# A change to a kernel

A Trainium2 kernel in Tile for eight cores. Each change is traced through the code before it is run; then its result is given, and at the end why.

## The inputs

From the reference program:

~~~python
kernel_name = 'mk_vit_tower_d1_tok_img2048_r4_a6f3b7'
~~~

The reference program's inputs, by name, type and shape, before any split over the cores:

~~~text
x: bfloat16 [16, 192, 64, 2]
L0_tok_log_dt: bfloat16 [192]
L0_tok_B_ri: bfloat16 [192, 64, 2]
L0_tok_inv_A_real: bfloat16 [192, 64]
L0_tok_A_imag: bfloat16 [192, 64]
L0_attn_weight_qkv: bfloat16 [3072, 512]
L0_attn_weight_proj: bfloat16 [512, 2048]
L0_ffn_router_weight: bfloat16 [64, 512]
L0_ffn_router_bias: bfloat16 [64]
L0_ffn_expert_bias: bfloat16 [64, 512]
~~~

## The kernel

This version passes the check below.

~~~python
import math
from contextlib import ExitStack
import ml_dtypes
import numpy as np
from concourse import mybir
from concourse.kernels.custom_comms.mesh import tile_mesh_alltoall_device, tile_mesh_allgather_device
F32 = mybir.dt.float32
I32 = mybir.dt.int32
I16 = mybir.dt.int16
BF16 = mybir.dt.bfloat16
ACT = mybir.ActivationFunctionType
ALU = mybir.AluOpType
AX = mybir.AxisListType
NCORE = 8
B, H, N, L = 16, 192, 64, 512
HL = H // NCORE
CB = B // NCORE
TOK = CB * H
NA = L // 128
NH, NKV, D = 16, 4, 128
E_ = 64
GROUPS = [list(range(8))]
TWO_PI = 2.0 * math.pi
SIN_SCALE = TWO_PI * (1.0 - 1e-6) / 65536.0
NEG = -1.0e30
EPS = 1e-5
def input_shard_spec():
    ax = ("core_a", "core_b", "hbm")
    return {
        "x": (None, ax, None, None),
        "L0_tok_log_dt": (ax,),
        "L0_tok_B_ri": (ax, None, None),
        "L0_tok_inv_A_real": (ax, None),
        "L0_tok_A_imag": (ax, None),
        "L0_attn_weight_qkv": (ax, None),
        "L0_attn_weight_proj": (None, ax),
    }
NW = HL * 128
NG = 2 * HL * NA
B1, B0 = 8, 16
HM = 16
NM = HM * (B1 + B0)
ND = (HL - HM) * 128
KF, KR = 100, 56
MAGIC = 12582912.0
MAGIC_TURN = MAGIC * 65536.0
def _tables():
    bf = ml_dtypes.bfloat16
    df = np.zeros((KF, NW + NG), np.float32)
    dr = np.zeros((KR, NM + NG + ND), np.float32)
    for h in range(HL):
        for piece in range(3):
            row = 32 * piece + h
            df[row, NG + h * 128 : NG + (h + 1) * 128] = np.arange(128) - 64
            for g in range(2):
                o = g * HL * NA + h * NA
                df[row, o : o + NA] = 128.0 * np.arange(NA) + 64
        for piece in range(2):
            row = 32 * piece + h
            if h < HM:
                dr[row, h * B1 : (h + 1) * B1] = B0 * np.arange(B1)
                o = HM * B1 + h * B0
                dr[row, o : o + B0] = np.arange(B0)
            else:
                o = NM + NG + (h - HM) * 128
                dr[row, o : o + 128] = np.arange(128)
            for g in range(2):
                o = g * HL * NA + h * NA
                dr[row, NM + o : NM + o + NA] = 128.0 * np.arange(NA)
    df[96, NG:] = 1.0
    df[97, : HL * NA] = 1.0
    df[98, HL * NA : NG] = 1.0
    df[99, NG:] = 1.0
    off = np.zeros((128, 128), np.float32)
    q = 16384.0
    off[96, 0::2] = q
    off[97, 0::2], off[97, 1::2] = q, -q
    off[98, :] = 2 * q
    off[99] = MAGIC
    swap = np.zeros((128, 128), np.float32)
    swap[np.arange(128), np.arange(128) ^ 1] = 1.0
    ident = np.eye(128, dtype=np.float32)
    i = np.arange(128)
    mask0 = np.where(i[None, :] <= i[:, None], 0.0, NEG)
    mask1 = np.where(np.arange(64)[None, :] <= (i % 64)[:, None], 0.0, NEG)
    consts = np.concatenate([ident, off, swap, mask0, mask1], axis=1)
    return df.astype(bf), dr.astype(bf), consts.astype(bf)
def kernel(tc, ins, outs):
    nc = tc.nc
    out = outs[0]
    df_np, dr_np, consts_np = _tables()
    df_d = nc.inline_tensor(df_np)
    dr_d = nc.inline_tensor(dr_np)
    consts_d = nc.inline_tensor(consts_np)
    x, log_dt, B_ri = ins["x"], ins["L0_tok_log_dt"], ins["L0_tok_B_ri"]
    invA, A_im = ins["L0_tok_inv_A_real"], ins["L0_tok_A_imag"]
    wqkv, wproj = ins["L0_attn_weight_qkv"], ins["L0_attn_weight_proj"]
    wr, rb, eb = ins["L0_ffn_router_weight"], ins["L0_ffn_router_bias"], ins["L0_ffn_expert_bias"]
    V, G, A, T = nc.vector, nc.gpsimd, nc.scalar, nc.tensor
    with ExitStack() as st:
        const = st.enter_context(tc.tile_pool(name="const", bufs=1))
        big = st.enter_context(tc.tile_pool(name="big", bufs=1))
        psum = st.enter_context(tc.psum_pool(name="psum", bufs=1))
        ssm_cm = tc.tile_pool(name="ssm", bufs=1)
        ssm = ssm_cm.__enter__()
        def ps(shape, dt, tag, name):
            return psum.tile(shape, dt, tag=tag, bufs={"q": 3, "s": 2, "t": 1, "o": 2}[tag], name=name)
        aim_b = ssm.tile([HL, N], BF16, name="aim_b")
        inv_b = ssm.tile([HL, N], BF16, name="inv_b")
        ldt_b = ssm.tile([HL, 1], BF16, name="ldt_b")
        bri = ssm.tile([HL, N, 2], BF16, name="bri")
        cst = const.tile([128, 576], BF16, name="cst")
        df = ssm.tile([KF, NW + NG], BF16, name="df")
        dr = ssm.tile([KR, NM + NG + ND], BF16, name="dr")
        xin = ssm.tile([128, 3, N * 2], BF16, name="xin")
        wq_nat = ssm.tile([128, 3, 512], BF16, name="wq_nat")
        wp_nat = const.tile([128, 4, 256], BF16, name="wp_nat")
        wr_nat = const.tile([E_, 512], BF16, name="wr_nat")
        rb_t = const.tile([1, E_], BF16, name="rb_t")
        eb_t = const.tile([E_ + 1, 512], BF16, name="eb_t")
        nc.sync.dma_start(out=inv_b[:], in_=invA[:, :])
        A.dma_start(out=ldt_b[:], in_=log_dt[:].unsqueeze(1))
        nc.sync.dma_start(out=aim_b[:], in_=A_im[:, :])
        A.dma_start(out=cst[:, 0:256], in_=consts_d[:, 0:256])
        nc.sync.dma_start(out=dr[:], in_=dr_d[:, :])
        A.dma_start(out=bri[:], in_=B_ri[:, :, :])
        nc.sync.dma_start(out=df[:, 0:1216], in_=df_d[:, 0:1216])
        nc.sync.dma_start(out=wq_nat[:], in_=wqkv[:, :].rearrange("(j p) f -> p j f", p=128))
        nc.sync.dma_start(
            out=xin[:],
            in_=x[:, :, :, :].rearrange("c h n r -> (c h) (n r)").rearrange("(j p) f -> p j f", p=128),
        )
        nc.sync.dma_start(out=df[:, 1216:], in_=df_d[:, 1216:])
        nc.sync.dma_start(out=cst[:, 256:], in_=consts_d[:, 256:])
        nc.sync.dma_start(out=wp_nat[:], in_=wproj[:, :].rearrange("(m p) e -> p m e", p=128))
        nc.sync.dma_start(out=wr_nat[:], in_=wr[:, :])
        nc.sync.dma_start(out=rb_t[:], in_=rb[:].unsqueeze(0))
        nc.sync.dma_start(out=eb_t[0:E_], in_=eb[:, :])
        ident = cst[:, 0:128]
        swap = cst[:, 256:384]
        mask0 = cst[:, 384:512]
        mask1 = cst[:, 512:576]
        epst = const.tile([128, 1], F32, name="epst")
        G.memset(epst[:], EPS)
        lr = ssm.tile([KR, 128], BF16, name="lr")
        G.memset(lr[:], 0.0)
        onesd = const.tile([128, 128], BF16, name="onesd")
        G.memset(onesd[:], 1.0 / L)
        ones = const.tile([1, 128], BF16, name="ones")
        G.memset(ones[:], 1.0)
        order = tc.manual_schedule(
            engines={mybir.EngineType.PE, mybir.EngineType.DVE, mybir.EngineType.Activation, mybir.EngineType.Pool}
        )
        order.__enter__()
        warm = ssm.tile([1, 1], F32, name="warm")
        A.activation(warm[:], epst[0:1], ACT.Exp)
        P2 = [HL, N, 2]
        def flat(t):
            return t.rearrange("h n r -> h (n r)")
        def two(ap):
            return ap.unsqueeze(2).broadcast_to(P2)
        dt = ssm.tile([HL, 1], F32, name="dt")
        A.activation(dt[:], ldt_b[:], ACT.Exp)
        eA = ssm.tile(P2, F32, name="eA")
        A.activation(eA[:], two(inv_b[:]), ACT.Exp)
        par = ssm.tile([HL, 5, N, 2], BF16, name="par")
        V.tensor_copy(par[:, 0], ldt_b[:].unsqueeze(2).broadcast_to(P2))
        V.tensor_copy(par[:, 1], two(inv_b[:]))
        V.tensor_copy(par[:, 2, :, 0], aim_b[:])
        V.tensor_scalar(par[:, 2, :, 1], aim_b[:], -1.0, None, op0=ALU.mult)
        lf = ssm.tile([128, 128], BF16, name="lf")
        V.tensor_copy(lf[:], cst[:, 128:256])
        f, fr, re = (ssm.tile(P2, F32, name=n) for n in ("f", "fr", "re"))
        V.tensor_scalar(re[:], eA[:], dt[:], -1.0, op0=ALU.mult, op1=ALU.mult)
        V.tensor_scalar(f[:], two(aim_b[:]), dt[:], 65536.0 / TWO_PI, op0=ALU.mult, op1=ALU.mult)
        rrem = ssm.tile(P2, F32, name="rrem")
        G.tensor_copy(lr[0:HL], flat(re[:]))
        G.tensor_tensor(flat(rrem[:]), flat(re[:]), lr[0:HL], op=ALU.subtract)
        G.tensor_copy(lr[32 : 32 + HL], flat(rrem[:]))
        G.tensor_copy(par[:, 3], two(bri[:, :, 0]))
        G.tensor_copy(par[:, 4, :, 0], bri[:, :, 1])
        G.tensor_scalar(par[:, 4, :, 1], bri[:, :, 1], -1.0, 1.0, op0=ALU.mult, op1=ALU.mult)
        V.tensor_scalar(fr[:], f[:], MAGIC_TURN, MAGIC_TURN, op0=ALU.add, op1=ALU.subtract)
        V.tensor_tensor(fr[:], f[:], fr[:], op=ALU.subtract)
        rem = fr
        for piece in range(3):
            view = lf[32 * piece : 32 * piece + HL, :]
            V.tensor_copy(view, flat(rem[:]))
            if piece < 2:
                nxt = ssm.tile(P2, F32, name=f"rem{piece}")
                V.tensor_tensor(flat(nxt[:]), flat(rem[:]), view, op=ALU.subtract)
                rem = nxt
        prT = ps([128, 5, HL], BF16, "o", "prT")
        for j in range(5):
            T.transpose(prT[:, j], flat(par[:, j]), ident[:HL, :HL])
        def small(name, k=1, dtp=F32):
            return ssm.tile([128, k, HL] if k > 1 else [128, HL], dtp, name=name)
        dtT, eAT, pT = small("dtT"), small("eAT"), small("pT", 3)
        A.activation(dtT[:], prT[:, 0], ACT.Exp)
        A.activation(eAT[:], prT[:, 1], ACT.Exp)
        V.tensor_copy(pT[:], prT[:, 2:5])
        aimT, bT = pT[:, 0], pT[:, 1:3]
        yi = small("yi", 2, I32)
        reT = small("reT")
        V.tensor_tensor(reT[:], eAT[:], dtT[:], op=ALU.mult)
        V.scalar_tensor_tensor(yi[:, 0], aimT, 65536.0 / TWO_PI, dtT[:], op0=ALU.mult, op1=ALU.mult)
        V.scalar_tensor_tensor(yi[:, 1], aimT, 32768.0 / TWO_PI, dtT[:], op0=ALU.mult, op1=ALU.mult)
        th = small("th")
        A.activation(th[:], reT[:], ACT.Tanh, scale=-0.5)
        den, a2 = small("den"), small("a2")
        G.tensor_tensor(den[:], eAT[:], eAT[:], op=ALU.mult)
        G.tensor_tensor(a2[:], aimT, aimT, op=ALU.mult)
        G.tensor_tensor(den[:], den[:], a2[:], op=ALU.add)
        mm = ssm.tile([128, NM], F32, name="mm")
        gmag = ssm.tile([128, NG], F32, name="gmag")
        mag = ssm.tile([128, HL, B1, B0], BF16, name="mag")
        magf = mag[:].rearrange("p h b c -> p (h b c)")
        for o, n, dst in (
            (0, NM, mm[:]),
            (NM, NG, gmag[:]),
            (NM + NG, 512, magf[:, HM * 128 : HM * 128 + 512]),
            (NM + NG + 512, 512, magf[:, HM * 128 + 512 :]),
        ):
            pr = ps([128, 512], F32, "q", "pr")
            T.matmul(pr[:, :n], lr[:], dr[:, o : o + n], start=True, stop=True)
            A.activation(dst, pr[:, :n], ACT.Exp)
        m1 = mm[:, 0 : HM * B1].rearrange("p (h b) -> p h b", h=HM)
        m0 = mm[:, HM * B1 :].rearrange("p (h b) -> p h b", h=HM)
        for i in range(4):
            hs = slice(4 * i, 4 * i + 4)
            G.tensor_tensor(
                mag[:, hs],
                m1[:, hs].unsqueeze(3).broadcast_to([128, 4, B1, B0]),
                m0[:, hs].unsqueeze(2).broadcast_to([128, 4, B1, B0]),
                op=ALU.mult,
            )
        def low16(ap):
            return ap.bitcast(I16)[..., ::2]
        sn = ssm.tile([128, NW], BF16, name="sn")
        wst = ssm.tile([128, NW], BF16, name="wst")
        def phase(o, n):
            pf = ps([128, 512], F32, "s", "pf")
            T.matmul(pf[:, :n], lf[0:KF, :], df[:, o : o + n], start=True, stop=True)
            return pf
        def sine(i):
            pf = phase(NG + i * 512, 512)
            A.activation(sn[:, i * 512 : (i + 1) * 512], low16(pf[:]), ACT.Sin, scale=SIN_SCALE)
        def weight(eng, i):
            s = slice(i * 512, (i + 1) * 512)
            eng.tensor_tensor(wst[:, s], magf[:, s], sn[:, s], op=ALU.mult)
        pfg = phase(0, NG)
        ti = ssm.tile([128, NG], I32, name="ti")
        V.tensor_copy(ti[:], pfg[:, :NG])
        A.preload_act_table(ACT.Sin)
        syh = small("syh", 2)
        A.activation(
            syh[:].rearrange("p k h -> p (k h)"),
            low16(yi[:].rearrange("p k h -> p (k h)")),
            ACT.Sin,
            scale=SIN_SCALE,
        )
        gsin = ssm.tile([128, NG], F32, name="gsin")
        A.activation(gsin[:], low16(ti[:]), ACT.Sin, scale=SIN_SCALE)
        sine(0)
        wq_mine = ssm.tile([128, NA, 384], BF16, name="wq_mine")
        for half in range(2):
            tp = ps([128, 2, 512], BF16, "t", "tp")
            for k in range(2):
                for j in range(3):
                    a = half * 2 + k
                    T.transpose(tp[:, k, j * 128 : (j + 1) * 128], wq_nat[:, j, a * 128 : (a + 1) * 128], ident)
            V.tensor_copy(wq_mine[:, half * 2 : half * 2 + 2], tp[:, :, 0:384])
        wqT = big.tile([128, NCORE, NA, 384], BF16, name="wqT")
        tile_mesh_allgather_device(
            tc,
            wqT[:].rearrange("p r a e -> p r (a e)"),
            wq_mine[:].rearrange("p a e -> p (a e)"),
            "R p f -> S p R f",
            replica_groups=GROUPS,
        )
        sine(1)
        cT = [ssm.tile([128, B, HL], BF16, name=f"cs{r}") for r in range(2)]
        ct = ps([128, 3, 128], BF16, "o", "ct")
        for j in range(3):
            T.transpose(ct[:, j, :], xin[:, j], ident)
        A.copy(cT[0][:].rearrange("p c h -> p (c h)"), ct[:].rearrange("p j q -> p (j q)"))
        weight(G, 0)
        weight(G, 1)
        ct1 = ps([128, B, HL], F32, "o", "ct1")
        T.matmul(ct1[:], swap, cT[0][:], start=True, stop=True)
        for i in range(2, 6):
            sine(i)
            if i == 3:
                A.copy(cT[1][:], ct1[:])
        A.preload_act_table_set("natural_log_exp_and_others")
        p, s2, t0 = small("p"), small("s2"), small("t0")
        sy, sh = syh[:, 0], syh[:, 1]
        V.tensor_scalar(p[:], th[:], 1.0, None, op0=ALU.add)
        V.scalar_tensor_tensor(den[:], th[:], 1.0, den[:], op0=ALU.subtract, op1=ALU.mult)
        V.reciprocal(den[:], den[:])
        def b2(ap):
            return ap.unsqueeze(1).broadcast_to([128, 2, HL])
        e1 = small("e1", 2)
        ma, mb, pp, bb, qq = small("ma", 2), small("mb", 2), small("pp", 2), small("bb", 2), small("qq", 2)
        V.scalar_tensor_tensor(bb[:], bT, 2.0, b2(den[:]), op0=ALU.mult, op1=ALU.mult)
        V.scalar_tensor_tensor(s2[:], sh, 2.0, sh, op0=ALU.mult, op1=ALU.mult)
        V.tensor_tensor(e1[:, 1], p[:], sy, op=ALU.mult)
        V.tensor_tensor(t0[:], s2[:], p[:], op=ALU.mult)
        gs = ssm.tile([128, 2, HL, NA], F32, name="gs")
        V.tensor_tensor(gs[:].rearrange("p g h a -> p (g h a)"), gmag[:], gsin[:], op=ALU.mult)
        V.scalar_tensor_tensor(e1[:, 0], th[:], 2.0, t0[:], op0=ALU.mult, op1=ALU.subtract)
        V.tensor_tensor(ma[:], e1[:], b2(eAT[:]), op=ALU.mult)
        V.tensor_tensor(mb[:], e1[:], b2(aimT), op=ALU.mult)
        V.tensor_tensor(pp[:, 0], ma[:, 0], mb[:, 1], op=ALU.subtract)
        V.tensor_tensor(pp[:, 1], mb[:, 0], ma[:, 1], op=ALU.add)
        V.tensor_tensor(ma[:], pp[:], b2(bb[:, 0]), op=ALU.mult)
        V.tensor_tensor(mb[:], pp[:], b2(bb[:, 1]), op=ALU.mult)
        V.tensor_tensor(qq[:, 0], ma[:, 0], mb[:, 1], op=ALU.subtract)
        V.tensor_tensor(qq[:, 1], mb[:, 0], ma[:, 1], op=ALU.add)
        xr = ssm.tile([128, 2, HL, NA], F32, name="xr")
        xi = ssm.tile([128, 2, HL, NA], F32, name="xi")
        g12 = ssm.tile([128, 2, HL, NA], F32, name="g12")
        for dst, k in ((xr, 0), (xi, 1)):
            V.tensor_tensor(
                dst[:],
                gs[:],
                qq[:, k].unsqueeze(1).unsqueeze(3).broadcast_to([128, 2, HL, NA]),
                op=ALU.mult,
            )
        V.tensor_tensor(g12[:, 0], xr[:, 0], xi[:, 1], op=ALU.add)
        V.tensor_tensor(g12[:, 1], xr[:, 1], xi[:, 0], op=ALU.subtract)
        u = ssm.tile([128, 2, HL, NA, B], BF16, name="u")
        def outer(eng, hg, r):
            hs = slice(hg * 8, hg * 8 + 8)
            cv = cT[r][:, :, hs].rearrange("p c h -> p h c").unsqueeze(2).broadcast_to([128, 8, NA, B])
            gv = g12[:, r, hs].unsqueeze(3).broadcast_to([128, 8, NA, B])
            eng.tensor_tensor(u[:, r, hs], cv, gv, op=ALU.mult)
        snd_h = big.tile([128, B, NA, HL], BF16, name="snd_h")
        snd_x = big.tile([128, B, NA, HL], BF16, name="snd_x")
        sq = ssm.tile([128, 3, B, NA, 8], BF16, name="sq")
        def ssm_heads(hg):
            kp = ps([128, 8, NA, B], F32, "o", "kp")
            for h8 in range(8):
                h = hg * 8 + h8
                for r in range(2):
                    T.matmul(
                        kp[:, h8].rearrange("p a c -> p (a c)"),
                        wst[:, h * 128 : (h + 1) * 128],
                        u[:, r, h].rearrange("p a c -> p (a c)"),
                        start=r == 0,
                        stop=r == 1,
                    )
            hv = snd_h[:, :, :, hg * 8 : hg * 8 + 8]
            A.copy(hv.rearrange("p c a h -> p a c h"), kp[:].rearrange("p h a c -> p a c h"))
            if hg < 2:
                A.activation(sq[:, hg].rearrange("p c a h -> p a c h"), kp[:].rearrange("p h a c -> p a c h"), ACT.Square)
            else:
                V.tensor_tensor(sq[:, hg], hv, hv, op=ALU.mult)
            return hv
        def norm_stats(hg, hv):
            stt = ps([128, 2, B, 8], F32, "q", "stt")
            for k, src in enumerate((hv, sq[:, hg])):
                for a in range(NA):
                    T.matmul(stt[:, k], onesd[:], src[:, :, a], start=a == 0, stop=a == NA - 1)
            m2, mub, var, rstd = (
                ssm.tile([128, B, 8], d, tag=n, bufs=2, name=n) for n, d in (("m2", F32), ("mub", BF16), ("var", F32), ("rstd", BF16))
            )
            A.activation(m2[:], stt[:, 0], ACT.Square)
            V.tensor_copy(mub[:], stt[:, 0])
            V.tensor_tensor(var[:], stt[:, 1], m2[:], op=ALU.subtract)
            A.activation(var[:], var[:], ACT.Ln, bias=epst[:])
            A.activation(rstd[:], var[:], ACT.Exp, scale=-0.5)
            xv = snd_x[:, :, :, hg * 8 : hg * 8 + 8]
            V.tensor_tensor(xv, hv, mub[:].unsqueeze(2).broadcast_to([128, B, NA, 8]), op=ALU.subtract)
            return xv, rstd
        def normalise(xv, rstd):
            V.tensor_tensor(xv, xv, rstd[:].unsqueeze(2).broadcast_to([128, B, NA, 8]), op=ALU.mult)
        outer(V, 0, 0)
        outer(G, 0, 1)
        outer(G, 2, 0)
        weight(V, 2)
        outer(V, 1, 0)
        outer(V, 1, 1)
        weight(V, 3)
        h0 = ssm_heads(0)
        outer(V, 2, 1)
        weight(V, 4)
        weight(V, 5)
        h1 = ssm_heads(1)
        n0 = norm_stats(0, h0)
        normalise(*n0)
        h2 = ssm_heads(2)
        n1 = norm_stats(1, h1)
        normalise(*n1)
        n2 = norm_stats(2, h2)
        normalise(*n2)
        G.memset(eb_t[E_ : E_ + 1], 1.0)
        zero = const.tile([128, 3 * E_], BF16, name="zero")
        G.memset(zero[:], 0.0)
        pb, p1s = [[], []], []
        for i in range(2):
            for c in range(CB):
                t = const.tile([128, 4, 64], BF16, name=f"pb{c}{i}")
                G.memset(t[:], 0.0)
                pb[c].append(t)
        for g in range(NKV):
            t = const.tile([128, 2, CB, 192], BF16, name=f"p1_{g}")
            G.memset(t[:, :, 1, 0:64], 0.0)
            p1s.append(t)
        rx = big.tile([128, NCORE, CB, NA, HL], BF16, name="rx")
        rh = big.tile([128, NCORE, CB, NA, HL], BF16, name="rh")
        for src, dst in ((snd_x, rx), (snd_h, rh)):
            tile_mesh_alltoall_device(
                tc,
                dst[:].rearrange("p s c a h -> p s (c a h)"),
                src[:].rearrange("p (s c) a h -> p s (c a h)", c=CB),
                replica_groups=GROUPS,
            )
        wp_mine = big.tile([128, 2, 576], BF16, name="wp_mine")
        tp = ps([128, 2, 512], BF16, "t", "tp2")
        for k in range(2):
            for m in range(4):
                T.transpose(tp[:, k, m * 128 : (m + 1) * 128], wp_nat[:, m, k * 128 : (k + 1) * 128], ident)
        V.tensor_copy(wp_mine[:, :, 0:512], tp[:])
        wsum = const.tile([E_, 1], F32, name="wsum")
        V.tensor_reduce(wsum[:], wr_nat[:], axis=AX.X, op=ALU.add)
        wrc = const.tile([E_, 512], BF16, name="wrc")
        V.tensor_scalar(wsum[:], wsum[:], -1.0 / L, None, op0=ALU.mult)
        V.tensor_scalar(wrc[:], wr_nat[:], wsum[:], None, op0=ALU.add)
        wrT = const.tile([128, NA, E_], BF16, name="wrT")
        tp = ps([128, NA, E_], BF16, "t", "tp3")
        for a in range(NA):
            T.transpose(tp[:, a, :], wrc[:, a * 128 : (a + 1) * 128], ident[:E_, :E_])
        V.tensor_copy(wrT[:], tp[:])
        rp = ps([128, 2, E_], F32, "o", "rp")
        for k in range(2):
            for m in range(4):
                T.matmul(rp[:, k], wp_nat[:, m, k * 128 : (k + 1) * 128], wrT[:, m], start=m == 0, stop=m == 3)
        A.copy(wp_mine[:, :, 512:576], rp[:])
        rbp = ps([128, E_], F32, "o", "rbp")
        T.matmul(rbp[:], ones[:], rb_t[:], start=True, stop=True)
        rbb = const.tile([128, E_], F32, name="rbb")
        A.copy(rbb[:], rbp[:])
        wpT = big.tile([128, NCORE, 2, 576], BF16, name="wpT")
        tile_mesh_allgather_device(
            tc,
            wpT[:].rearrange("p r k e -> p r (k e)"),
            wp_mine[:].rearrange("p k e -> p (k e)"),
            "R p f -> S p R f",
            replica_groups=GROUPS,
        )
        ssm_cm.__exit__(None, None, None)
        sb = st.enter_context(tc.tile_pool(name="sb", bufs=2, reuse_waits="tile"))
        xT = big.tile([128, NA, TOK], BF16, name="xT")
        hT = big.tile([128, NA, TOK], BF16, name="hT")
        def by_token(dst, src):
            for o, n, c, r, h in ((0, 192, 0, 0, 0), (256, 120, 1, 0, 0), (376, 8, 1, 5, 0), (192, 16, 1, 5, 8), (208, 48, 1, 6, 0)):
                if n < HL:
                    G.tensor_copy(dst[:, :, o : o + n], src[:, r, c, :, h : h + n])
                else:
                    G.tensor_copy(
                        dst[:, :, o : o + n].rearrange("p a (r h) -> p a r h", h=HL),
                        src[:, r : r + n // HL, c].rearrange("p r a h -> p a r h"),
                    )
        scale = 1.0 / math.sqrt(D)
        oT = big.tile([128, NH, TOK], BF16, name="oT")
        vs = []
        def project_v():
            for t in range(3):
                vp = ps([128, NKV, D], F32, "q", "vp")
                for a in range(NA):
                    T.matmul(vp[:], xT[:, a, t * 128 : (t + 1) * 128], wqT[:, 1::2, a, 256:384], start=a == 0, stop=a == NA - 1)
                vt = const.tile([128, NKV, D], BF16, name=f"v{t}")
                A.copy(vt[:], vp[:])
                vs.append(vt)
        qkv = []
        for g in range(NKV):
            q0 = const.tile([128, 4, CB, 128], BF16, name=f"q0_{g}")
            q1 = const.tile([128, CB, 4, 64], BF16, name=f"q1_{g}")
            kt = const.tile([128, TOK], BF16, name=f"kt_{g}")
            qkv.append((q0, q1, kt))
        def project(g, i):
            q0, q1, kt = qkv[g]
            blk = g * 6 + i
            pp = ps([128, TOK], F32, "q", "qkp")
            for a in range(NA):
                T.matmul(
                    pp[:].rearrange("p (c r h) -> p c r h", c=CB, r=NCORE),
                    wqT[:, blk // 3, a, (blk % 3) * 128 : (blk % 3 + 1) * 128],
                    rx[:, :, :, a].rearrange("p r c h -> p c r h"),
                    start=a == 0,
                    stop=a == NA - 1,
                )
            v = pp[:].rearrange("p (c s) -> p c s", c=CB)
            lo, hi = v[:, :, 0:128], v[:, :, 128:192]
            if i == 4:
                V.tensor_copy(kt[:].rearrange("p (k s) -> p k s", k=3)[:, 0:3:2], lo)
                A.copy(kt[:, 128:256].rearrange("p (c s) -> p c s", c=CB), hi)
            else:
                V.tensor_scalar(q0[:, i], lo, scale, None, op0=ALU.mult)
                A.mul(q1[:, :, i], hi, scale)
        class Soft:
            def __init__(self, g, c):
                self.g, self.c = g, c
                self.nm = sb.tile([128, 6], F32, tag="nm", bufs=3, name="nm")
                self.ss = sb.tile([128, 6], F32, tag="ss", bufs=3, name="ss")
                self.rs = sb.tile([128, 6], F32, tag="rs6", bufs=3, name="rs6")
                self.p0 = sb.tile([128, 4, 128], BF16, tag="p0", bufs=3, name="p0")
            def scores0(self):
                q0, _, kt = qkv[self.g]
                ko = self.c * 192 + (0 if self.c == 0 else 64)
                s0 = self.s0 = ps([128, 4, 128], F32, "s", "s0")
                T.matmul(s0[:], ident, mask0.unsqueeze(1).broadcast_to([128, 4, 128]), start=True, stop=False)
                for i in range(4):
                    T.matmul(s0[:, i], q0[:, i, self.c], kt[:, ko : ko + 128], start=False, stop=i == 3)
                V.tensor_reduce(self.nm[:, 0:4], s0[:], axis=AX.X, op=ALU.max, negate=True)
            def scores1(self):
                _, q1, kt = qkv[self.g]
                c = self.c
                mo = 128 if c == 0 else 0
                s1_ = self.s1 = ps([128, 2, 192], F32, "s", "s1_")
                T.matmul(
                    s1_[:, :, mo : mo + 64], ident, mask1.unsqueeze(1).broadcast_to([128, 2, 64]),
                    start=True, stop=False, skip_group_check=True,
                )
                for i in range(2):
                    T.matmul(
                        s1_[:, i], q1[:, c, 2 * i : 2 * i + 2].rearrange("p i s -> p (i s)"), kt[:, c * 192 : c * 192 + 192],
                        start=False, stop=i == 1, skip_group_check=True,
                    )
                V.tensor_reduce(self.nm[:, 4:6], s1_[:], axis=AX.X, op=ALU.max, negate=True)
            def exps0(self):
                for i in range(4):
                    A.activation(
                        self.p0[:, i], self.s0[:, i], ACT.Exp, bias=self.nm[:, i : i + 1], accum_out=self.ss[:, i : i + 1]
                    )
            def exps1(self):
                for i in range(2):
                    A.activation(
                        p1s[self.g][:, i, self.c], self.s1[:, i], ACT.Exp,
                        bias=self.nm[:, 4 + i : 5 + i], accum_out=self.ss[:, 4 + i : 5 + i],
                    )
            def scale0(self):
                p0, rs = self.p0, self.rs
                V.reciprocal(rs[:, 0:4], self.ss[:, 0:4])
                for i in range(4):
                    if i < 2:
                        V.tensor_scalar(p0[:, i], p0[:, i], rs[:, i : i + 1], None, op0=ALU.mult)
                    else:
                        G.tensor_scalar(p0[:, i], p0[:, i], rs[:, i : i + 1], 1.0, op0=ALU.mult, op1=ALU.mult)
            def scale1(self):
                p1, rs, c = p1s[self.g], self.rs, self.c
                V.reciprocal(rs[:, 4:6], self.ss[:, 4:6])
                V.tensor_scalar(p1[:, 0, c], p1[:, 0, c], rs[:, 4:5], None, op0=ALU.mult)
                G.tensor_scalar(p1[:, 1, c], p1[:, 1, c], rs[:, 5:6], 1.0, op0=ALU.mult, op1=ALU.mult)
        def transposed(sm, between=lambda: None):
            g, c = sm.g, sm.c
            p0, p1f = sm.p0, p1s[g][:].rearrange("p i c t -> p i (c t)")
            pt = ps([128, 1024], BF16, "t", "pt")
            for i in range(4):
                T.transpose(pt[:, i * 128 : (i + 1) * 128], p0[:, i], ident)
            ko = 0 if c == 0 else 256
            for i in range(2):
                T.transpose(pt[:, 512 + i * 128 : 640 + i * 128], p1f[:, i, ko : ko + 128], ident)
            for i in range(2):
                T.transpose(pt[:, 768 + i * 128 : 896 + i * 128], p1f[:, i, 128:256], ident)
            pts = sb.tile([128, 768], BF16, tag="pts", bufs=3, name="pts")
            V.tensor_copy(pts[:], pt[:, 0:768])
            between()
            rows = slice(64 * c, 64 * c + 64)
            A.copy(pb[c][g % 2][rows], pt[rows, 768:1024].rearrange("p (i s) -> p i s", i=4))
            return pts
        def values(g, c, pts):
            og = oT[:, 4 * g : 4 * g + 4]
            op = ps([128, 4, 128], F32, "o", "op")
            T.matmul(op[:].rearrange("p i s -> p (i s)"), vs[2 * c][:, g], pts[:, 0:512], start=True, stop=True)
            A.copy(og[:, :, 256 * c : 256 * c + 128], op[:])
            op1 = ps([128, 4, 64], F32, "o", "op1")
            T.matmul(op1[:], vs[1][:, g], pb[c][g % 2][:], start=True, stop=False)
            T.matmul(op1[:], vs[2 * c][:, g], pts[:, 512:768].rearrange("p (i s) -> p i s", i=4), start=False, stop=True)
            V.tensor_copy(og[:, :, 128 + 64 * c : 192 + 64 * c], op1[:])
        every_all = big.tile([128, 3, NCORE, 512], BF16, name="every_all")
        lgs = []
        accs = {}
        def proj(t, heads, first=False):
            ts = slice(t * 128, (t + 1) * 128)
            if first:
                if not lgs:
                    lgs.append(ps([128, 3, E_], F32, "q", "lg"))
                    T.matmul(lgs[0][:].rearrange("p t e -> p (t e)"), ident, zero[:], start=True, stop=False, skip_group_check=True)
                accs[t] = ps([128, 512], F32, "s" if t == 2 else "q", "acc")
            acc, lg = accs[t], lgs[0][:, t]
            if first:
                for a in range(NA):
                    T.matmul(lg, hT[:, a, ts], wrT[:, a], start=False, stop=False, skip_group_check=True)
                    T.matmul(acc[:, a * 128 : (a + 1) * 128], hT[:, a, ts], ident, start=a == 0, stop=False)
            for k in heads:
                T.matmul(acc[:], oT[:, k, ts], wpT[:, k // 2, k % 2, 0:512], start=False, stop=k == NH - 1)
                T.matmul(
                    lg, oT[:, k, ts], wpT[:, k // 2, k % 2, 512:576], start=False, stop=k == NH - 1, skip_group_check=True
                )
        def ffn(t):
            acc, lg = accs[t], lgs[0][:, t]
            w = lambda shape, name, dtp=F32: sb.tile(shape, dtp, tag=name, name=name)
            st6, mv, rs = w([128, 6], "st6"), w([128, 2], "mv"), w([128, 1], "rs")
            V.bn_stats(st6[:], acc[:])
            V.bn_aggr(mv[:], st6[:])
            A.activation(rs[:], mv[:, 1:2], ACT.Ln, bias=epst[:])
            A.activation(rs[:], rs[:], ACT.Exp, scale=-0.5)
            yield
            lo, t8 = w([128, E_], "lo"), w([128, 8], "t8")
            V.scalar_tensor_tensor(lo[:], lg, rs[:], rbb[:], op0=ALU.mult, op1=ALU.add)
            V.max(t8[:], lo[:])
            nmx, e, z, e8, sk = w([128, 1], "nmx"), w([128, E_], "e"), w([128, 1], "z"), w([128, 8], "e8"), w([128, 1], "sk")
            V.tensor_scalar(nmx[:], t8[:, 0:1], -1.0, None, op0=ALU.mult)
            A.activation(e[:], lo[:], ACT.Exp, bias=nmx[:], accum_out=z[:])
            A.activation(e8[:], t8[:], ACT.Exp, bias=nmx[:], accum_out=sk[:])
            mr = w([128, E_], "mr")
            V.match_replace(mr[:], t8[:], lo[:], -3.0e38)
            yield
            rz, rsS, al = w([128, 1], "rz"), w([128, 1], "rsS"), w([128, 1], "al")
            wf, wt = w([128, E_], "wf"), w([128, E_ + 1], "wt", BF16)
            V.reciprocal(rz[:], z[:])
            V.scalar_tensor_tensor(wf[:], mr[:], -2.9e38, e[:], op0=ALU.is_lt, op1=ALU.mult)
            V.tensor_scalar(wt[:, 0:E_], wf[:], rz[:], None, op0=ALU.mult)
            V.scalar_tensor_tensor(rsS[:], sk[:], rz[:], rs[:], op0=ALU.mult, op1=ALU.mult)
            V.scalar_tensor_tensor(wt[:, E_ : E_ + 1], rsS[:], -1.0, mv[:, 0:1], op0=ALU.mult, op1=ALU.mult)
            yield
            wp_ = ps([E_ + 1, 128], BF16, "t", "wp_")
            T.transpose(wp_[:], wt[:], ident)
            V.tensor_scalar(al[:], rsS[:], 1.0, None, op0=ALU.add)
            wT = w([E_ + 1, 128], "wT", BF16)
            V.tensor_copy(wT[:], wp_[:])
            pe = ps([128, 512], F32, "o", "pe")
            T.matmul(pe[:], wT[:], eb_t[:], start=True, stop=True)
            base = w([128, 512], "base")
            A.activation(base[:], acc[:], ACT.Copy, scale=al[:])
            yield
            mine = sb.tile([128, 512], BF16, tag="mine", bufs=3, name="mine")
            V.tensor_tensor(mine[:], pe[:], base[:], op=ALU.add)
            every = every_all[:, t]
            tile_mesh_allgather_device(tc, every, mine[:], "R p f -> S p R f", replica_groups=GROUPS)
            ov = out[:, :, :].rearrange("(r c) h l -> c h r l", c=CB)
            if t == 0:
                nc.sync.dma_start(out=ov[0, 0:128], in_=every)
            elif t == 2:
                nc.sync.dma_start(out=ov[1, 0:128], in_=every)
            else:
                nc.sync.dma_start(out=ov[0, 128:192], in_=every[0:64])
                nc.sync.dma_start(out=ov[1, 128:192], in_=every[64:128])
        def drain(gen):
            for _ in gen:
                pass
        by_token(xT, rx)
        for i in (4, 0, 1, 2, 3):
            project(0, i)
        def heads(t, a, b):
            return lambda: proj(t, range(a, b), first=a == 0)
        fill = [(lambda g=g, i=i: project(g, i)) for g in range(1, NKV) for i in (4, 0, 1, 2, 3)]
        fill += [heads(t, a, a + 3) for t in range(2) for a in (0, 3, 6, 9)]
        counts = [(2, 1), (2, 1), (1, 1), (2, 1), (1, 1), (2, 1), (2, 2), (2, 1)]
        def take(n):
            for _ in range(n):
                fill.pop(0)()
        units = [(g, c) for g in range(NKV) for c in range(CB)]
        sm = Soft(*units[0])
        sm.scores0()
        sm.scores1()
        sm.exps0()
        sm.exps1()
        for n, (g, c) in enumerate(units):
            last = n == len(units) - 1
            take(counts[n][0])
            sm.scale0()
            if not last:
                nxt = Soft(*units[n + 1])
                nxt.scores0()
            sm.scale1()
            if not last:
                nxt.scores1()
            if n == 0:
                project_v()
                by_token(hT, rh)
            if last:
                proj(0, range(12, 16))
                f0, f1, f2 = ffn(0), ffn(1), ffn(2)
            pts = transposed(sm, nxt.exps0 if not last else lambda: None)
            if not last:
                nxt.exps1()
            take(counts[n][1])
            if last:
                next(f0)
            values(g, c, pts)
            sm = nxt
        next(f0)
        proj(2, range(0, 6), first=True)
        next(f0)
        proj(1, range(12, 16))
        next(f0)
        proj(2, range(6, 12))
        next(f1)
        drain(f0)
        next(f1)
        next(f1)
        proj(2, range(12, 16))
        next(f1)
        next(f2)
        drain(f1)
        drain(f2)
        order.__exit__(None, None, None)
~~~

## The check

Each version is built for the chip and then run in the instruction-level simulator with its race detector on. The run must end, and the outputs must be finite and agree with the reference within bounds. A version can fail by a data race, a semaphore race, a deadlock, NaN or inf, wrong values, a read of memory that it has not written, or a refusal by the build. The simulator fills memory that was never written with NaN and refuses most reads of bytes that still belong to an earlier tile. Tile gives a tile its slot at its first write; tiles of one tag take their slots in the order in which the code first writes them, while other ready work may be reordered; a deadlock over slots is found when the kernel is built.

## Change 1, to the kernel above

~~~diff
--- before.py
+++ after.py
@@ -104,7 +104,7 @@
         ssm_cm = tc.tile_pool(name="ssm", bufs=1)
         ssm = ssm_cm.__enter__()
         def ps(shape, dt, tag, name):
-            return psum.tile(shape, dt, tag=tag, bufs={"q": 3, "s": 2, "t": 1, "o": 2}[tag], name=name)
+            return psum.tile(shape, dt, tag=tag, bufs={"q": 2, "s": 4, "t": 1, "o": 1}[tag], name=name)
         aim_b = ssm.tile([HL, N], BF16, name="aim_b")
         inv_b = ssm.tile([HL, N], BF16, name="inv_b")
         ldt_b = ssm.tile([HL, 1], BF16, name="ldt_b")
@@ -264,7 +264,7 @@
         sine(0)
         wq_mine = ssm.tile([128, NA, 384], BF16, name="wq_mine")
         for half in range(2):
-            tp = ps([128, 2, 512], BF16, "t", "tp")
+            tp = ps([128, 2, 512], BF16, "to"[half], "tp")
             for k in range(2):
                 for j in range(3):
                     a = half * 2 + k
@@ -286,7 +286,7 @@
         A.copy(cT[0][:].rearrange("p c h -> p (c h)"), ct[:].rearrange("p j q -> p (j q)"))
         weight(G, 0)
         weight(G, 1)
-        ct1 = ps([128, B, HL], F32, "o", "ct1")
+        ct1 = ps([128, B, HL], F32, "t", "ct1")
         T.matmul(ct1[:], swap, cT[0][:], start=True, stop=True)
         for i in range(2, 6):
             sine(i)
@@ -339,7 +339,7 @@
         snd_x = big.tile([128, B, NA, HL], BF16, name="snd_x")
         sq = ssm.tile([128, 3, B, NA, 8], BF16, name="sq")
         def ssm_heads(hg):
-            kp = ps([128, 8, NA, B], F32, "o", "kp")
+            kp = ps([128, 8, NA, B], F32, "s", "kp")
             for h8 in range(8):
                 h = hg * 8 + h8
                 for r in range(2):
@@ -437,7 +437,7 @@
             for m in range(4):
                 T.matmul(rp[:, k], wp_nat[:, m, k * 128 : (k + 1) * 128], wrT[:, m], start=m == 0, stop=m == 3)
         A.copy(wp_mine[:, :, 512:576], rp[:])
-        rbp = ps([128, E_], F32, "o", "rbp")
+        rbp = ps([128, E_], F32, "q", "rbp")
         T.matmul(rbp[:], ones[:], rb_t[:], start=True, stop=True)
         rbb = const.tile([128, E_], F32, name="rbb")
         A.copy(rbb[:], rbp[:])
@@ -575,7 +575,7 @@
             op = ps([128, 4, 128], F32, "o", "op")
             T.matmul(op[:].rearrange("p i s -> p (i s)"), vs[2 * c][:, g], pts[:, 0:512], start=True, stop=True)
             A.copy(og[:, :, 256 * c : 256 * c + 128], op[:])
-            op1 = ps([128, 4, 64], F32, "o", "op1")
+            op1 = ps([128, 4, 64], F32, "t", "op1")
             T.matmul(op1[:], vs[1][:, g], pb[c][g % 2][:], start=True, stop=False)
             T.matmul(op1[:], vs[2 * c][:, g], pts[:, 512:768].rearrange("p (i s) -> p i s", i=4), start=False, stop=True)
             V.tensor_copy(og[:, :, 128 + 64 * c : 192 + 64 * c], op1[:])
@@ -588,7 +588,7 @@
                 if not lgs:
                     lgs.append(ps([128, 3, E_], F32, "q", "lg"))
                     T.matmul(lgs[0][:].rearrange("p t e -> p (t e)"), ident, zero[:], start=True, stop=False, skip_group_check=True)
-                accs[t] = ps([128, 512], F32, "s" if t == 2 else "q", "acc")
+                accs[t] = ps([128, 512], F32, "s" if t else "q", "acc")
             acc, lg = accs[t], lgs[0][:, t]
             if first:
                 for a in range(NA):
@@ -670,17 +670,15 @@
         sm.exps1()
         for n, (g, c) in enumerate(units):
             last = n == len(units) - 1
-            take(counts[n][0])
-            sm.scale0()
             if not last:
                 nxt = Soft(*units[n + 1])
                 nxt.scores0()
+                nxt.scores1()
+            take(counts[n][0])
+            sm.scale0()
             sm.scale1()
-            if not last:
-                nxt.scores1()
             if n == 0:
                 project_v()
-                by_token(hT, rh)
             if last:
                 proj(0, range(12, 16))
                 f0, f1, f2 = ffn(0), ffn(1), ffn(2)
@@ -691,6 +689,8 @@
             if last:
                 next(f0)
             values(g, c, pts)
+            if n == 1:
+                by_token(hT, rh)
             sm = nxt
         next(f0)
         proj(2, range(0, 6), first=True)
~~~

### Trace

1. The hunks in order:
   - `ps`: tag sizes go from q3/s2/t1/o2 to q2/s4/t1/o1.
   - `tp`: half 1 moves to tag "o".
   - `ct1`: "o" to "t".
   - `kp`: "o" to "s".
   - `rbp`: "o" to "q".
   - `op1`: "o" to "t".
   - `acc`: t=1 joins t=2 on "s".
   - Unit loop: `nxt.scores0()` and `nxt.scores1()` now stand before `take(counts[n][0])` and `sm.scale0()`.
   - `by_token(hT, rh)` moves from n==0 before `transposed` to n==1 after `values`.

2. Bank sum. 2+4+1+1 = 8 banks, the same total as 3+2+1+2, and the Trainium skill's PSUM page gives eight banks of 2 KiB. Moved tiles: `tp` is 2·512·2 = 2048 bytes, `ct1` 16·24·4 = 1536, `kp` 8·4·16·4 = 2048, `rbp` 256, `op1` 1024, `acc` 2048. Each fits one bank. `"to"[half]` yields "t" then "o", both keys of the dict. The sizes hold.

3. Tag "o" with one slot, early part. The order is `prT`, `tp` half 1, `ct`, `rp`. `prT` is read by two `A.activation` and `V.tensor_copy(pT[:], ...)`, all issued before half 1 transposes. `tp` half 1 is emptied by the `wq_mine` copy before `ct`. `ct` is emptied by `A.copy(cT[0]...)` long before `rp`. No releasing reader is issued after the next writer on its engine.

4. Tag "t", early part. `tp` half 0 is copied by V, then `ct1` is written, and its reader `A.copy(cT[1][:], ct1[:])` comes at i==3. ACT reaches it after sine(2) and sine(3), which need only "s" slots. `tp2` and `tp3` follow, each with its V copy. In order.

5. Tag "s", early part. The phases (`pfg`, six sines) and then three `kp` share four slots. Each phase is read by V or ACT directly after its matmul. `kp` hg 0 and 1 are read by two ACT instructions and hg 2 by one, each issued before anything that could need the slot again. Closed.

6. Tag "q" with two slots: does `lg` plus `acc` of t=0 starve a projection? Both are held past the last projection. `fill` has 15 projections and then 8 `heads`. Cumulative takes after each n: 3, 6, 8, 11, 13, 16, 20, 23. At n=5 the first take runs items 14 and 15, the last projections; its second take runs item 16, which creates `lg` and `acc` 0. `project_v` ran at n=0. No "q" tile is made after that, so two slots suffice.

7. Tag "s" in attention. Unit 0 holds two slots; unit 1's scores take the other two at n=0. Unit 2's scores at n=1 reuse unit 0's slots, whose exps were issued before the loop. At n=6 unit 7's scores come first, then item 20 = heads(1,0,3) creates `acc` 1, needing a slot from unit 6, whose exps were issued at n=5. `acc` 2 comes after the loop, when unit 7's exps have been issued or a slot is free. No cycle.

8. Tags "t" and "o" at the end. `pt` is read by V into `pts` and by ACT into `pb`, before `op1` reuses the slot; `op1` needs `pb` anyway. `wp_` arises only in the fourth `next` of each `ffn`, after the last `values`. `pe` of f0 is read at `drain(f0)`, before the fourth `next(f1)` makes the next `pe`; f1's is read in `drain(f1)` before f2 reaches its own. The single slot is freed in time.

9. `by_token(hT, rh)` at n==1: first read of `hT` is in `proj(..., first=True)`, item 16, n=5. The writer stands earlier in program order. Closed.

10. Scores ahead of `take`: are the next unit's `q0`, `q1`, `kt` written when the matmuls read them? Units are (0,0), (0,1), (1,0), ... At n=0 `nxt` is (0,1), group 0, fully projected by `for i in (4, 0, 1, 2, 3): project(0, i)`. Fine on that trip.

11. At n=1 `nxt` is (1,0), group 1. `fill` opens with group 1's projections in order i = 4, 0, 1, 2, 3. At n=0 `counts[0] = (2, 1)` took three: i = 4, 0, 1. So `kt_1` is written, with `q0[:, 0]`, `q0[:, 1]`, `q1[:, :, 0]` and `q1[:, :, 1]`. The next two, i = 2 and 3, belong to `take(counts[1][0])`, which takes 2. In the old text that take stood before `nxt.scores0()`, making five just in time. It now stands after both scores, and `counts` is unchanged.

12. `scores0` at n=1 issues `T.matmul(s0[:, i], q0[:, i, self.c], ...)` for i = 0..3. For i = 2 and 3 it reads `q0_1[:, 2, 0]` and `q0_1[:, 3, 0]`. Their only writer, `V.tensor_scalar(q0[:, i], lo, scale, ...)`, is traced later. `scores1` likewise reads `q1[:, 0, 2:4]` before `A.mul(q1[:, :, i], hi, scale)` for i = 2, 3. Can reordering rescue this? No: the engines are under `tc.manual_schedule`, and dependencies follow traced order, so the later write is held behind the read as a WAR.

13. What is in those bytes? `q0_1` and `q1_1` are separately named tiles of `const` with bufs=1, with no memset on them. The operands are thus unwritten, on every schedule. NaN would reach `nm` and p0 if the run continued.

14. Later trips repeat it: at n=3 group 2 needs items 6 to 10 while 8 are done; at n=5 group 3 needs 11 to 15 while 13 are done. Both are short by i = 2 and 3.

15. Weighing: the PSUM re-tagging closes, with no deadlock over slots and no illegal operand found. The scores moved ahead of their projections are a certain fault, ordered but wrong: no race, since the WAR edge is tracked. The forecast is a read of never-written memory at n=1, with NaN as its downstream sign.

Verdict before the run: it reads memory that it has not written, or goes out of bounds (chance of passing: 3 in 100).

### Result

The version read memory that it had not written, or went out of bounds.

~~~text
concourse.bass_interp.WorkerFailure: Worker process crashed during simulation: 1 (exit code 1), 2 (exit code 1), 3 (exit code 1), 4 (exit code 1), 5 (exit code 1), 6 (exit code 1), 7 (exit code 1), 8 (exit code 1)
Worker 1 raised RuntimeError: Attempt to read data for sbuf tensor q0_1_543 (id: 106) accessed memory that's uninitialized
(The other workers' errors are in this exception's `raised`, and on stderr.)
~~~

## Trying a fix

Steps 11 to 14 already found this fault. The message's `q0_1_543` is group 1's tile `q0_1`, and "uninitialized" is its slices `[:, 2]` and `[:, 3]`, whose projections stand behind the moved scores at n=1. Groups 2 and 3 get the same cure, through cumulative takes of 5, 10 and 15 after n=0, 2 and 4.

~~~diff
--- before.py
+++ after.py
@@ -659,5 +659,5 @@
         fill = [(lambda g=g, i=i: project(g, i)) for g in range(1, NKV) for i in (4, 0, 1, 2, 3)]
         fill += [heads(t, a, a + 3) for t in range(2) for a in (0, 3, 6, 9)]
-        counts = [(2, 1), (2, 1), (1, 1), (2, 1), (1, 1), (2, 1), (2, 2), (2, 1)]
+        counts = [(3, 2), (2, 1), (1, 1), (2, 1), (1, 1), (1, 0), (2, 2), (2, 1)]
         def take(n):
             for _ in range(n):
~~~

Cumulative takes become 5, 8, 10, 13, 15, 16, 20, 23, so each group is projected before its first scores and all 23 items run. Item 16 still comes at n=5, after `by_token(hT, rh)`, the last "q" projection and group 0's values; from n=6 on the takes match the old ones. The remaining risk is an accumulation fault in the re-tagged PSUM tiles that the early stop hid; the order of their readers makes that unlikely. Chance of passing: 90 in 100.

The patched version passed the check.

The run confirms that five projections before each new group's scores end the unwritten read; it does not test each re-tagged tile alone, and nothing was run on a chip. The patch cures the fault and keeps the early scores. It gives up the filler at n=5 between `transposed` and `values`, where `(1, 0)` takes nothing. The cause ties "uninitialized" to slices `[:, 2]` and `[:, 3]`, but the message names only the tensor; slice 2, read first, is likely.

## Why change 1 failed

The rule comes from the code: all five projections of a group must be issued before that group's scores, because those scores read all four query slices and the key tile. Before the change, `take(counts[n][0])` stood ahead of `nxt.scores0()` and supplied the last two just in time.

A chip would be harmed too (not run). The matmuls would multiply whatever bytes the tile's SBUF held, and the later projection cannot mend scores already taken.

The trace in hindsight. The forecast was right, by the real cause. Steps 11 and 12 decided it, and they hold; the totals of step 6 and the shortfall of two in step 14 agree with a recount. The result settles that the unwritten read stops the run before any NaN travels, which step 13 left conditional. The failing version was built and reached simulation, so the build found no slot deadlock in the PSUM re-tagging of steps 2 to 8, and the patched version passed with those tags unchanged.

To carry over. When a consumer is moved ahead of a queue-draining call such as `take`, recount the items already drained before each trip's first read, especially where a new group's tiles begin.
